# Output head interleaved with the last down-projection, its accumulator moved to another PSUM tensor, and a minimum matmul width on the tensor engine

A Trainium2 kernel in raw Bass, reviewed for correctness before it was run.

## The reference

~~~python
import numpy as np
import jax
import jax.numpy as jnp
def _softmax(x, axis=-1):
    return jax.nn.softmax(x, axis=axis)
def _gelu(x):
    return jax.nn.gelu(x, approximate=True)
def _silu(x):
    return jax.nn.silu(x)
def _sigmoid(x):
    return jax.nn.sigmoid(x)
def _layernorm(x, axis=-1, eps=1e-05):
    m = jnp.mean(x, axis=axis, keepdims=True)
    v = jnp.var(x, axis=axis, keepdims=True)
    return (x - m) / jnp.sqrt(v + eps)
def _scatter_add(tgt, idx, src, axis=0):
    return tgt.at[idx].add(src)
def _segment_sum(src, seg, n):
    return jax.ops.segment_sum(src, seg, n)
kernel_name = 'mk_rec_standalone_d1_rec_r8_518ced'
def setup_inputs(seed: int=0):
    np.random.seed(seed)
    _w = jnp.asarray
    def _rec_inputs():
        import jax
        import jax.numpy as jnp
        _rk = jax.random.key(seed)
        r_x = jax.random.randint(jax.random.fold_in(_rk, 1), (2048, 26, 8), 0, 125000, jnp.int32)
        return r_x
    r_x = _rec_inputs()
    def _L0_rec_setup():
        import jax, jax.numpy as jnp
        import numpy as np
        V = 125000
        D = 64
        F = 26
        L = 8
        B = 512
        IN_DIM = F * D
        HIDDENS = (1024, 1024, 512)
        key = jax.random.key(seed)
        ks = jax.random.split(key, 4 + 4 * len(HIDDENS))
        inp = {}
        inp['x'] = jax.random.randint(ks[0], (B, F, L), 0, V, dtype=jnp.int64)
        inp['emb_table'] = jax.random.normal(ks[1], (V, D), dtype=jnp.float32) * 0.01
        ki = 2
        for i, h in enumerate(HIDDENS):
            inp[f'w1_{i}'] = jax.random.normal(ks[ki], (IN_DIM, h), dtype=jnp.float32) * 0.02
            inp[f'b1_{i}'] = jnp.zeros((h,), dtype=jnp.float32)
            inp[f'w2_{i}'] = jax.random.normal(ks[ki + 1], (h, IN_DIM), dtype=jnp.float32) * 0.02
            inp[f'b2_{i}'] = jnp.zeros((IN_DIM,), dtype=jnp.float32)
            ki += 2
        inp['lin_w'] = jax.random.normal(ks[ki], (IN_DIM, 1), dtype=jnp.float32) * 0.02
        inp['lin_b'] = jnp.zeros((1,), dtype=jnp.float32)
        return inp
    _L0_rec_all = _L0_rec_setup()
    _L0_rec_in = {k: v for k, v in _L0_rec_all.items() if k in ('emb_table', 'w1_0', 'b1_0', 'w2_0', 'b2_0', 'w1_1', 'b1_1', 'w2_1', 'b2_1', 'w1_2', 'b1_2', 'w2_2', 'b2_2', 'lin_w', 'lin_b')}
    del _L0_rec_all
    return {'r_x': r_x, 'L0_rec_emb_table': _L0_rec_in['emb_table'], 'L0_rec_w1_0': _L0_rec_in['w1_0'], 'L0_rec_b1_0': _L0_rec_in['b1_0'], 'L0_rec_w2_0': _L0_rec_in['w2_0'], 'L0_rec_b2_0': _L0_rec_in['b2_0'], 'L0_rec_w1_1': _L0_rec_in['w1_1'], 'L0_rec_b1_1': _L0_rec_in['b1_1'], 'L0_rec_w2_1': _L0_rec_in['w2_1'], 'L0_rec_b2_1': _L0_rec_in['b2_1'], 'L0_rec_w1_2': _L0_rec_in['w1_2'], 'L0_rec_b1_2': _L0_rec_in['b1_2'], 'L0_rec_w2_2': _L0_rec_in['w2_2'], 'L0_rec_b2_2': _L0_rec_in['b2_2'], 'L0_rec_lin_w': _L0_rec_in['lin_w'], 'L0_rec_lin_b': _L0_rec_in['lin_b']}
def reference(r_x, L0_rec_emb_table, L0_rec_w1_0, L0_rec_b1_0, L0_rec_w2_0, L0_rec_b2_0, L0_rec_w1_1, L0_rec_b1_1, L0_rec_w2_1, L0_rec_b2_1, L0_rec_w1_2, L0_rec_b1_2, L0_rec_w2_2, L0_rec_b2_2, L0_rec_lin_w, L0_rec_lin_b):
    import jax
    import jax.numpy as jnp
    def _L0_rec_ref(x, emb_table, w1_0, b1_0, w2_0, b2_0, w1_1, b1_1, w2_1, b2_1, w1_2, b1_2, w2_2, b2_2, lin_w, lin_b):
        import jax, jax.numpy as jnp
        import numpy as np
        V = 125000
        D = 64
        F = 26
        L = 8
        B = 512
        IN_DIM = F * D
        HIDDENS = (1024, 1024, 512)
        pooled = emb_table[x].sum(axis=2)
        feat = pooled.reshape(x.shape[0], -1)
        for w1, b1, w2, b2 in ((w1_0, b1_0, w2_0, b2_0), (w1_1, b1_1, w2_1, b2_1), (w1_2, b1_2, w2_2, b2_2)):
            h = jax.nn.relu(feat @ w1 + b1)
            feat = jax.nn.relu(h @ w2 + b2 + feat)
        return jax.nn.sigmoid(feat @ lin_w + lin_b)
    y = _L0_rec_ref(r_x, L0_rec_emb_table, L0_rec_w1_0, L0_rec_b1_0, L0_rec_w2_0, L0_rec_b2_0, L0_rec_w1_1, L0_rec_b1_1, L0_rec_w2_1, L0_rec_b2_1, L0_rec_w1_2, L0_rec_b1_2, L0_rec_w2_2, L0_rec_b2_2, L0_rec_lin_w, L0_rec_lin_b)
    return y
_drawn_inputs = setup_inputs
def setup_inputs(seed=0):
    import zlib
    import numpy as np
    out = dict(_drawn_inputs(seed))
    spreads = {'L0_rec_b1_0': (0.0, 0.8),
     'L0_rec_b2_0': (0.0, 0.427),
     'L0_rec_b1_1': (0.0, 0.8),
     'L0_rec_b2_1': (0.0, 0.8),
     'L0_rec_b1_2': (0.0, 2.0),
     'L0_rec_b2_2': (0.0, 2.0)}
    factors = {'L0_rec_emb_table': 8.0,
     'L0_rec_w1_0': 8.0,
     'L0_rec_w2_0': 7.998,
     'L0_rec_w1_1': 8.0,
     'L0_rec_w1_2': 6.839,
     'L0_rec_w2_2': 3.446}
    for name, (base, spread) in spreads.items():
        noise = np.random.default_rng([zlib.crc32(name.encode()), seed]).standard_normal(out[name].shape)
        drawn = base * np.exp(spread * noise) if base else spread * noise
        out[name] = jnp.asarray(drawn.astype(out[name].dtype))
    for name, factor in factors.items():
        out[name] = (out[name] * factor).astype(out[name].dtype)
    return out
~~~

## The kernel before

This version passed the check below.

~~~python
import concourse.bass as bass
from concourse import mybir
from contextlib import ExitStack
def build_rec(nc, r_x, table, w1s, b1s, w2s, b2s, lin_w, lin_b, out):
    F32 = mybir.dt.float32
    ALU = mybir.AluOpType
    ACT = mybir.ActivationFunctionType
    AX_X = mybir.AxisListType.X
    P = 128
    BATCH, FIELDS, BAG = r_x.shape
    DIM = table.shape[1]
    FEATS = FIELDS * DIM
    CHUNKS = FEATS // P
    FPC = P // DIM
    BLOCKS = len(w1s)
    HC = [w.shape[1] // P for w in w1s]
    HMAX = max(HC)
    HALF = P // 2
    WIDE, NARROW, SMALL = 4, 2, 1
    UNITS = WIDE * HALF // P
    SMALL_PASSES = 2
    WIDE_PASSES = (BATCH // HALF - NARROW - SMALL_PASSES * SMALL) // WIDE
    PASSES = WIDE_PASSES + 1 + SMALL_PASSES
    SLOTS = CHUNKS
    WSLOTS = 4
    assert FEATS % P == 0 and DIM == HALF and FPC == 2
    assert (WIDE_PASSES * WIDE + NARROW + SMALL_PASSES * SMALL) * HALF == BATCH
    IDX_HALF = (CHUNKS + 1) // 2
    matrices = [w for pair in zip(w1s, w2s) for w in pair]
    ROWS = [w.shape[0] // P for w in matrices]
    COLS = [w.shape[1] // P for w in matrices]
    PIECES = []
    for i, (rs, cs) in enumerate(zip(ROWS, COLS)):
        r_cut, c_cut = (rs + 1) // 2, (cs + 1) // 2
        PIECES += ([(i, 0, r_cut, 0, cs), (i, r_cut, rs, 0, cs)] if i == 0 else
                   [(i, 0, rs, 0, c_cut), (i, 0, rs, c_cut, cs)])
    PIECE_COUNT = len(PIECES)
    assert PIECE_COUNT % WSLOTS == 0
    WSIZE = max((r1 - r0) * (c1 - c0) * P for _, r0, r1, c0, c1 in PIECES)
    HID = sum(HC)
    RES = BLOCKS * CHUNKS
    HID0 = [sum(HC[:i]) for i in range(BLOCKS)]
    VEC = [b.shape[0] // P for b in b1s + b2s] + [CHUNKS]
    VEC0 = [sum(VEC[:i]) for i in range(len(VEC))]
    NVEC = sum(VEC)
    VEC_DMAS = len(VEC) + 1
    OUT0 = [sum(COLS[1:i]) for i in range(2 * BLOCKS + 1)]
    HEAD_BANK = OUT0[2 * BLOCKS] % 2
    assert (OUT0[2 * BLOCKS] + 1) % 2 == 0
    def rounds_before(p, fills, each):
        if fills == WIDE:
            return p * (WIDE * each)
        if fills == NARROW:
            return p * (NARROW * each) + WIDE_PASSES * (WIDE - NARROW) * each
        return p * each + (WIDE_PASSES * (WIDE - SMALL) + NARROW - SMALL) * each
    def fill_order(fills):
        return [(g, r) for g in range(CHUNKS) for r in range(fills)]
    LATER = sum(r * c for r, c in list(zip(ROWS, COLS))[1:])
    def fills_due(blocks, fills):
        return blocks * 19 * fills // (WIDE * LATER)
    ctx = ExitStack()
    with ctx:
        def sb(name, shape, dt=F32):
            return ctx.enter_context(nc.sbuf_tensor(name, shape, dt))
        def pb(name, shape):
            return ctx.enter_context(nc.psum_tensor(name, shape, F32))
        def sem(name):
            return ctx.enter_context(nc.semaphore(name))
        weights = sb("weights", [P, WSLOTS, WSIZE])
        idx_a = sb("idx_a", [P, UNITS, IDX_HALF * FPC * BAG], r_x.dtype)
        idx_b = sb("idx_b", [P, UNITS, (CHUNKS - IDX_HALF) * FPC * BAG], r_x.dtype)
        rows = sb("rows", [P, SLOTS, BAG * DIM])
        pooled = sb("pooled", [P, CHUNKS, UNITS, P])
        feat = sb("feat", [P, CHUNKS, UNITS * P])
        hidden = sb("hidden", [P, HMAX, UNITS * P])
        presum = sb("presum", [P, 2, UNITS * P])
        ident = sb("ident", [P, P])
        vec_rows = sb("vec_rows", [NVEC, P])
        vecs = sb("vecs", [P, NVEC])
        head_bias = sb("head_bias", [1, 1])
        prob = sb("prob", [1, UNITS * P])
        BANK = 512
        PER_BANK = BANK // (UNITS * P)
        first_sum = pb("first_sum", [P, HC[0], UNITS * P])
        turned = pb("turned", [P, 2, BANK])
        sums = pb("sums", [P, 2, BANK])
        vec_rows_loaded = sem("vec_rows_loaded")
        vecs_turned = sem("vecs_turned")
        vecs_ready = sem("vecs_ready")
        ident_zeroed = sem("ident_zeroed")
        ident_ready = sem("ident_ready")
        idx_a_loaded = sem("idx_a_loaded")
        idx_b_loaded = sem("idx_b_loaded")
        rows_landed = [sem(f"rows_landed_{s}") for s in range(SLOTS)]
        fills_begun = sem("fills_begun")
        chunks_begun = sem("chunks_begun")
        fills_pooled = sem("fills_pooled")
        chunks_turned = sem("chunks_turned")
        feat_copied = sem("feat_copied")
        weight_landed = [sem(f"weight_landed_{s}") for s in range(WSLOTS)]
        first_piece_used = sem("first_piece_used")
        hidden_summed = sem("hidden_summed")
        hidden_ready = sem("hidden_ready")
        feat_summed = sem("feat_summed")
        residual_added = sem("residual_added")
        feat_ready = sem("feat_ready")
        logit_summed = sem("logit_summed")
        prob_ready = sem("prob_ready")
        prob_stored = sem("prob_stored")
        def block_of(j, k, m):
            _, r0, _, c0, c1 = PIECES[j]
            at = ((k - r0) * (c1 - c0) + m - c0) * P
            return weights[:, j % WSLOTS, at:at + P]
        block = ctx.enter_context(nc.Block())
        @block.gpsimd
        def _(pool):
            nc.gpsimd.memset(ident[:, :], 0.0).then_inc(ident_zeroed, 1)
            pool.wait_ge(ident_zeroed, 1)
            nc.gpsimd.affine_select(out=ident[:, :], in_=ident[:, :], compare_op=ALU.not_equal,
                                    fill=1.0, base=0, pattern=[[-1, P]],
                                    channel_multiplier=1).then_inc(ident_ready, 1)
            def gather(p, fills):
                for n, (g, r) in enumerate(fill_order(fills)):
                    if (g, r) == (0, 0):
                        pool.wait_ge(idx_a_loaded, p * 32 + 32)
                    if (g, r) == (IDX_HALF, 0):
                        pool.wait_ge(idx_b_loaded, p * 32 + 32)
                    idx, g0 = (idx_a, 0) if g < IDX_HALF else (idx_b, IDX_HALF)
                    if fills == SMALL:
                        u, col = 0, (g - g0) * BAG
                    else:
                        u, col = r // FPC, ((g - g0) * FPC + r % FPC) * BAG
                    s = n % SLOTS
                    pool.wait_ge(fills_pooled, rounds_before(p, fills, SLOTS) + (n + 1))
                    pool.sem_inc(fills_begun, 1)
                    for b in range(BAG):
                        pool.indirect_dma_start(
                            out=rows[:, s, b * DIM:(b + 1) * DIM], out_offset=None, in_=table,
                            in_offset=bass.IndirectOffsetOnAxis(ap=idx[:, u, col + b:col + b + 1], axis=0),
                        ).then_inc(rows_landed[s], 16)
            with pool.Fori(0, WIDE_PASSES) as p:
                gather(p, WIDE)
            gather(WIDE_PASSES, NARROW)
            with pool.Fori(WIDE_PASSES + 1, PASSES) as p:
                gather(p, SMALL)
        @block.vector
        def _(dve):
            dve.sem_inc(fills_pooled, SLOTS)
            def sum_bags(p, fills, start, end):
                for n in range(start, end):
                    g, r = fill_order(fills)[n]
                    if r == 0:
                        dve.wait_ge(chunks_turned, p * CHUNKS + (g + 1))
                    dve.wait_ge(rows_landed[n % SLOTS],
                                rounds_before(p, fills, BAG * 16) + (n // SLOTS + 1) * BAG * 16)
                    parts = ([(slice(0, HALF), slice(f * HALF, (f + 1) * HALF), 0, f) for f in range(FPC)]
                             if fills == SMALL else [(slice(0, P), slice(0, P), r // FPC, r % FPC)])
                    for to, of, u, f in parts:
                        last = nc.vector.tensor_reduce(
                            out=pooled[to, g, u, f * DIM:(f + 1) * DIM],
                            in_=rows[of, n % SLOTS, :].rearrange("p (b d) -> p d b", b=BAG),
                            axis=AX_X, op=ALU.add)
                    last.then_inc(fills_pooled, 1)
            def one_pass(p, fills, early, after, after_fills):
                sum_bags(p, fills, early, fills * CHUNKS)
                N = fills * HALF
                blocks = done = 0
                for i in range(BLOCKS):
                    if i:
                        blocks += ROWS[2 * i] * COLS[2 * i]
                    for m in range(CHUNKS):
                        n = i * CHUNKS + m
                        dve.wait_ge(feat_summed, p * RES + (n + 1))
                        if n >= 2:
                            dve.wait_ge(feat_ready, p * RES + (n - 1))
                        col = VEC0[BLOCKS + i] + m
                        nc.vector.scalar_tensor_tensor(
                            out=presum[:, n % 2, 0:N], in0=sums[:, (OUT0[2 * i + 1] + m) % 2, 0:N],
                            scalar=vecs[:, col:col + 1], in1=feat[:, m, 0:N],
                            op0=ALU.add, op1=ALU.add).then_inc(residual_added, 1)
                        blocks += ROWS[2 * i + 1]
                        if after is not None:
                            due = fills_due(blocks, fills)
                            sum_bags(after, after_fills, done, due)
                            done = due
            dve.wait_ge(vecs_turned, 1)
            nc.vector.tensor_copy(vecs[:, :], sums[:, 0, 0:NVEC]).then_inc(vecs_ready, 1)
            dve.wait_ge(vecs_ready, 1)
            early = {f: fills_due(LATER, f) for f in (WIDE, NARROW, SMALL)}
            sum_bags(0, WIDE, 0, early[WIDE])
            with dve.Fori(0, WIDE_PASSES - 1) as p:
                one_pass(p, WIDE, early[WIDE], p + 1, WIDE)
            one_pass(WIDE_PASSES - 1, WIDE, early[WIDE], WIDE_PASSES, NARROW)
            one_pass(WIDE_PASSES, NARROW, early[WIDE], WIDE_PASSES + 1, SMALL)
            assert SMALL_PASSES == 2
            one_pass(PASSES - 2, SMALL, early[NARROW], PASSES - 1, SMALL)
            one_pass(PASSES - 1, SMALL, early[SMALL], None, None)
        @block.tensor
        def _(pe):
            pe.sem_inc(chunks_turned, CHUNKS)
            pe.wait_ge(ident_ready, 1)
            pe.wait_ge(vec_rows_loaded, VEC_DMAS * 16)
            nc.tensor.transpose(sums[:, 0, 0:NVEC], vec_rows[:, :],
                                ident[0:NVEC, 0:NVEC]).then_inc(vecs_turned, 1)
            pe.wait_ge(vecs_ready, 1)
            def piece_landed(p, j):
                pe.wait_ge(weight_landed[j % WSLOTS], p * (PIECE_COUNT // WSLOTS * 16) + (j // WSLOTS + 1) * 16)
            def turn(p, fills, k):
                pe.wait_ge(fills_pooled, rounds_before(p, fills, SLOTS) + (SLOTS + (k + 1) * fills))
                if fills == SMALL:
                    pe.sem_inc(chunks_begun, 1)
                W = min(fills * HALF, P)
                for u in range(fills * HALF // W):
                    last = nc.tensor.transpose(turned[:, k % 2, u * W:(u + 1) * W],
                                               pooled[0:W, k, u, :], ident[0:W, 0:W])
                last.then_inc(chunks_turned, 1)
            def first_matrix(p, fills):
                N = fills * HALF
                turn(p, fills, 0)
                for k in range(CHUNKS):
                    if k + 1 < CHUNKS - 1:
                        turn(p, fills, k + 1)
                    if k == CHUNKS - 1:
                        turn(p, fills, k)
                    pe.wait_ge(feat_copied, p * CHUNKS + (k + 1))
                    j = 0 if k < PIECES[1][1] else 1
                    if k == PIECES[j][1]:
                        piece_landed(p, j)
                    for m in range(HC[0]):
                        last = nc.tensor.matmul(
                            first_sum[:, m, 0:N], block_of(j, k, m), feat[:, k, 0:N],
                            start=(k == 0 and m % PER_BANK == 0), stop=(k == CHUNKS - 1),
                            skip_group_check=True)
                        if k == CHUNKS - 1 and m % PER_BANK == PER_BANK - 1:
                            last.then_inc(hidden_summed, PER_BANK)
                    if k == PIECES[0][2] - 1:
                        last.then_inc(first_piece_used, 1)
            def later_matrix(p, fills, i):
                N = fills * HALF
                blk, down = i // 2, i % 2
                if down:
                    inputs, ready, before = hidden, hidden_ready, p * HID + HID0[blk]
                    own, own_before, done = residual_added, p * RES + blk * CHUNKS, feat_summed
                else:
                    inputs, ready, before = feat, feat_ready, p * RES + (blk - 1) * CHUNKS
                    own, own_before, done = hidden_ready, p * HID + HID0[blk], hidden_summed
                emptied = hidden_ready if down else residual_added
                for j in (2 * i, 2 * i + 1):
                    piece_landed(p, j)
                    for m in range(PIECES[j][3], PIECES[j][4]):
                        if m >= 2:
                            pe.wait_ge(own, own_before + (m - 1))
                        elif i > 1 and m == 0:
                            pe.wait_ge(emptied, before + (ROWS[i] - 1))
                        bank = (OUT0[i] + m) % 2
                        for k in range(ROWS[i]):
                            if m == 0:
                                pe.wait_ge(ready, before + (k + 1))
                            last = nc.tensor.matmul(sums[:, bank, 0:N], block_of(j, k, m),
                                                    inputs[:, k, 0:N], start=(k == 0),
                                                    stop=(k == ROWS[i] - 1))
                        last.then_inc(done, 1)
            def head(p, fills):
                N = fills * HALF
                pe.wait_ge(residual_added, p * RES + (RES - 1))
                for k in range(CHUNKS):
                    pe.wait_ge(feat_ready, p * RES + (RES - CHUNKS + k + 1))
                    col = VEC0[-1] + k
                    last = nc.tensor.matmul(sums[0:1, HEAD_BANK, 0:N], vecs[:, col:col + 1],
                                            feat[:, k, 0:N], start=(k == 0), stop=(k == CHUNKS - 1))
                last.then_inc(logit_summed, 1)
            def one_pass(p, fills):
                first_matrix(p, fills)
                for i in range(1, 2 * BLOCKS):
                    later_matrix(p, fills, i)
                head(p, fills)
            with pe.Fori(0, WIDE_PASSES) as p:
                one_pass(p, WIDE)
            one_pass(WIDE_PASSES, NARROW)
            with pe.Fori(WIDE_PASSES + 1, PASSES) as p:
                one_pass(p, SMALL)
        @block.scalar
        def _(act):
            for n, v in enumerate(b1s + b2s + [lin_w.rearrange("n o -> (n o)")]):
                act.dma_start(vec_rows[VEC0[n]:VEC0[n] + VEC[n], :],
                              v.rearrange("(k p) -> k p", p=P)).then_inc(vec_rows_loaded, 16)
            act.dma_start(head_bias[:, :], lin_b.rearrange("(a b) -> a b", a=1)).then_inc(vec_rows_loaded, 16)
            act.wait_ge(vec_rows_loaded, VEC_DMAS * 16)
            act.wait_ge(vecs_ready, 1)
            def relus(p, fills, i):
                N = fills * HALF
                blk, down = i // 2, i % 2
                for m in range(COLS[i]):
                    if down:
                        n = blk * CHUNKS + m
                        act.wait_ge(residual_added, p * RES + (n + 1))
                        nc.scalar.activation(feat[:, m, 0:N], presum[:, n % 2, 0:N],
                                             ACT.Relu).then_inc(feat_ready, 1)
                    else:
                        act.wait_ge(hidden_summed, p * HID + (HID0[blk] + m + 1))
                        source = sums[:, (OUT0[i] + m) % 2, 0:N] if i else first_sum[:, m, 0:N]
                        col = VEC0[blk] + m
                        nc.scalar.activation(hidden[:, m, 0:N], source, ACT.Relu,
                                             bias=vecs[:, col:col + 1]).then_inc(hidden_ready, 1)
            def one_pass(p, fills):
                N = fills * HALF
                for k in range(CHUNKS):
                    act.wait_ge(chunks_turned, p * CHUNKS + (CHUNKS + k + 1))
                    nc.scalar.copy(feat[:, k, 0:N], turned[:, k % 2, 0:N]).then_inc(feat_copied, 1)
                for i in range(2 * BLOCKS):
                    relus(p, fills, i)
                act.wait_ge(logit_summed, p + 1)
                nc.scalar.activation(prob[:, 0:N], sums[0:1, HEAD_BANK, 0:N], ACT.Sigmoid,
                                     bias=head_bias[:, :]).then_inc(prob_ready, 1)
                act.wait_ge(prob_ready, p + 1)
                act.dma_start(out.rearrange("n o -> o n")[:, bass.ds(rounds_before(p, fills, HALF), N)],
                              prob[:, 0:N]).then_inc(prob_stored, 16)
                act.wait_ge(prob_stored, p * 16 + 16)
            with act.Fori(0, WIDE_PASSES) as p:
                one_pass(p, WIDE)
            one_pass(WIDE_PASSES, NARROW)
            with act.Fori(WIDE_PASSES + 1, PASSES) as p:
                one_pass(p, SMALL)
        @block.sync
        def _(sp):
            def load_idx(p, fills, part):
                tile, done, g0, g1 = ((idx_a, idx_a_loaded, 0, IDX_HALF),
                                      (idx_b, idx_b_loaded, IDX_HALF, CHUNKS))[part]
                n = rounds_before(p, fills, HALF)
                for h in range(2):
                    if fills == SMALL:
                        to = tile[h * HALF:(h + 1) * HALF, 0, 0:(g1 - g0) * BAG].rearrange(
                            "s (g b) -> s g b", b=BAG)
                        of = r_x.rearrange("n (g f) b -> n f g b", f=FPC)[bass.ds(n, HALF), h, g0:g1, :]
                    else:
                        w = fills * HALF // 2
                        to = tile[:, h, :] if fills == WIDE else tile[h * w:(h + 1) * w, 0, :]
                        of = r_x.rearrange("n f b -> n (f b)")[bass.ds(n + h * w, w),
                                                                g0 * FPC * BAG:g1 * FPC * BAG]
                    sp.dma_start(to, of).then_inc(done, 16)
            def load_piece(j):
                i, r0, r1, c0, c1 = PIECES[j]
                to = weights[:, j % WSLOTS, 0:(r1 - r0) * (c1 - c0) * P]
                sp.dma_start(to.rearrange("p (k c) -> p k c", k=r1 - r0),
                             matrices[i].rearrange("(k p) c -> p k c", p=P)[:, r0:r1, c0 * P:c1 * P]
                             ).then_inc(weight_landed[j % WSLOTS], 16)
            def piece_used(p, j):
                i, c1 = PIECES[j][0], PIECES[j][4]
                if j == 0:
                    sp.wait_ge(first_piece_used, p + 1)
                elif i % 2:
                    sp.wait_ge(feat_summed, p * RES + (i // 2 * CHUNKS + c1))
                else:
                    sp.wait_ge(hidden_summed, p * HID + (HID0[i // 2] + c1))
            def one_pass(p, fills, after, after_fills):
                pooled_before = rounds_before(p, fills, SLOTS) + SLOTS
                for j in range(PIECE_COUNT):
                    if j == 0 and after is not None:
                        sp.wait_ge(fills_pooled, pooled_before + IDX_HALF * fills)
                        load_idx(after, after_fills, 0)
                    if j == 1 and after is not None:
                        sp.wait_ge(fills_pooled, pooled_before + CHUNKS * fills)
                        load_idx(after, after_fills, 1)
                    if j + WSLOTS < PIECE_COUNT or after is not None:
                        piece_used(p, j)
                        load_piece((j + WSLOTS) % PIECE_COUNT)
            load_idx(0, WIDE, 0)
            load_idx(0, WIDE, 1)
            for j in range(WSLOTS):
                load_piece(j)
            with sp.Fori(0, WIDE_PASSES - 1) as p:
                one_pass(p, WIDE, p + 1, WIDE)
            one_pass(WIDE_PASSES - 1, WIDE, WIDE_PASSES, NARROW)
            one_pass(WIDE_PASSES, NARROW, WIDE_PASSES + 1, SMALL)
            one_pass(PASSES - 2, SMALL, PASSES - 1, SMALL)
            one_pass(PASSES - 1, SMALL, None, None)
_INS = ["r_x", "emb_table", "w1_0", "b1_0", "w2_0", "b2_0", "w1_1", "b1_1", "w2_1", "b2_1",
        "w1_2", "b1_2", "w2_2", "b2_2", "lin_w", "lin_b"]
def kernel(**inputs):
    import numpy as np
    import concourse.bacc as bacc
    from concourse.bass_utils import run_bass_kernel_spmd
    nc = bacc.Bacc("TRN2", target_bir_lowering=False, num_devices=1)
    arrays, aps = {}, {}
    for name in _INS:
        a = np.ascontiguousarray(inputs[name if name == "r_x" else f"L0_rec_{name}"])
        arrays[f"in_{name}"] = a
        aps[name] = nc.dram_tensor(f"in_{name}", a.shape, mybir.dt.from_np(a.dtype),
                                   kind="ExternalInput").ap()
    out = nc.dram_tensor("out_0", (arrays["in_r_x"].shape[0], 1), mybir.dt.float32,
                         kind="ExternalOutput").ap()
    build_rec(nc, aps["r_x"], aps["emb_table"],
              [aps[f"w1_{i}"] for i in range(3)], [aps[f"b1_{i}"] for i in range(3)],
              [aps[f"w2_{i}"] for i in range(3)], [aps[f"b2_{i}"] for i in range(3)],
              aps["lin_w"], aps["lin_b"], out)
    return run_bass_kernel_spmd(nc, [arrays], core_ids=[0]).results[0]["out_0"]
~~~

## The change

The head used to run as a separate phase after the last residual block, so the tensor engine waited there for the last ReLUs. It is now issued one chunk at a time inside the last down-projection, two output chunks behind it, and accumulates in `first_sum`, which is idle by then, so `sums` is left to the ping-pong of the block matmuls. Matmuls in the 64-sample passes are widened to 96 columns. The extra columns stream leftover values, and no later step uses the results.

~~~diff
--- before.py
+++ after.py
@@ -43,11 +43,9 @@
     VEC = [b.shape[0] // P for b in b1s + b2s] + [CHUNKS]
     VEC0 = [sum(VEC[:i]) for i in range(len(VEC))]
     NVEC = sum(VEC)
     VEC_DMAS = len(VEC) + 1
-    OUT0 = [sum(COLS[1:i]) for i in range(2 * BLOCKS + 1)]
-    HEAD_BANK = OUT0[2 * BLOCKS] % 2
-    assert (OUT0[2 * BLOCKS] + 1) % 2 == 0
+    OUT0 = [sum(COLS[1:i]) for i in range(2 * BLOCKS)]
     def rounds_before(p, fills, each):
         if fills == WIDE:
             return p * (WIDE * each)
         if fills == NARROW:
@@ -196,8 +194,10 @@
             one_pass(PASSES - 2, SMALL, early[NARROW], PASSES - 1, SMALL)
             one_pass(PASSES - 1, SMALL, early[SMALL], None, None)
         @block.tensor
         def _(pe):
+            LEAST = 96
+            HEAD_LAG = 2
             pe.sem_inc(chunks_turned, CHUNKS)
             pe.wait_ge(ident_ready, 1)
             pe.wait_ge(vec_rows_loaded, VEC_DMAS * 16)
             nc.tensor.transpose(sums[:, 0, 0:NVEC], vec_rows[:, :],
@@ -214,9 +214,9 @@
                     last = nc.tensor.transpose(turned[:, k % 2, u * W:(u + 1) * W],
                                                pooled[0:W, k, u, :], ident[0:W, 0:W])
                 last.then_inc(chunks_turned, 1)
             def first_matrix(p, fills):
-                N = fills * HALF
+                N = max(fills * HALF, LEAST)
                 turn(p, fills, 0)
                 for k in range(CHUNKS):
                     if k + 1 < CHUNKS - 1:
                         turn(p, fills, k + 1)
@@ -235,9 +235,9 @@
                             last.then_inc(hidden_summed, PER_BANK)
                     if k == PIECES[0][2] - 1:
                         last.then_inc(first_piece_used, 1)
             def later_matrix(p, fills, i):
-                N = fills * HALF
+                N = max(fills * HALF, LEAST)
                 blk, down = i // 2, i % 2
                 if down:
                     inputs, ready, before = hidden, hidden_ready, p * HID + HID0[blk]
                     own, own_before, done = residual_added, p * RES + blk * CHUNKS, feat_summed
@@ -259,22 +259,24 @@
                             last = nc.tensor.matmul(sums[:, bank, 0:N], block_of(j, k, m),
                                                     inputs[:, k, 0:N], start=(k == 0),
                                                     stop=(k == ROWS[i] - 1))
                         last.then_inc(done, 1)
-            def head(p, fills):
-                N = fills * HALF
-                pe.wait_ge(residual_added, p * RES + (RES - 1))
-                for k in range(CHUNKS):
-                    pe.wait_ge(feat_ready, p * RES + (RES - CHUNKS + k + 1))
-                    col = VEC0[-1] + k
-                    last = nc.tensor.matmul(sums[0:1, HEAD_BANK, 0:N], vecs[:, col:col + 1],
-                                            feat[:, k, 0:N], start=(k == 0), stop=(k == CHUNKS - 1))
-                last.then_inc(logit_summed, 1)
+                        if i == 2 * BLOCKS - 1 and m >= HEAD_LAG:
+                            head(p, fills, m - HEAD_LAG)
+            def head(p, fills, k):
+                N = max(fills * HALF, LEAST)
+                pe.wait_ge(feat_ready, p * RES + (RES - CHUNKS + k + 1))
+                col = VEC0[-1] + k
+                last = nc.tensor.matmul(first_sum[0:1, 0, 0:N], vecs[:, col:col + 1],
+                                        feat[:, k, 0:N], start=(k == 0), stop=(k == CHUNKS - 1))
+                if k == CHUNKS - 1:
+                    last.then_inc(logit_summed, 1)
             def one_pass(p, fills):
                 first_matrix(p, fills)
                 for i in range(1, 2 * BLOCKS):
                     later_matrix(p, fills, i)
-                head(p, fills)
+                for k in range(CHUNKS - HEAD_LAG, CHUNKS):
+                    head(p, fills, k)
             with pe.Fori(0, WIDE_PASSES) as p:
                 one_pass(p, WIDE)
             one_pass(WIDE_PASSES, NARROW)
             with pe.Fori(WIDE_PASSES + 1, PASSES) as p:
@@ -309,9 +311,9 @@
                     nc.scalar.copy(feat[:, k, 0:N], turned[:, k % 2, 0:N]).then_inc(feat_copied, 1)
                 for i in range(2 * BLOCKS):
                     relus(p, fills, i)
                 act.wait_ge(logit_summed, p + 1)
-                nc.scalar.activation(prob[:, 0:N], sums[0:1, HEAD_BANK, 0:N], ACT.Sigmoid,
+                nc.scalar.activation(prob[:, 0:N], first_sum[0:1, 0, 0:N], ACT.Sigmoid,
                                      bias=head_bias[:, :]).then_inc(prob_ready, 1)
                 act.wait_ge(prob_ready, p + 1)
                 act.dma_start(out.rearrange("n o -> o n")[:, bass.ds(rounds_before(p, fills, HALF), N)],
                               prob[:, 0:N]).then_inc(prob_stored, 16)
~~~

## The check

The check is the build for the chip, then a run in the instruction-level simulator with its race detector on. The run must end, and the outputs must be finite and agree with the reference within bounds. The ways it can end:

A. it passes
B. a data race: two accesses to the same memory (SBUF, PSUM or DRAM) that nothing orders, a PSUM bank conflict among them
C. a semaphore race: a wait that different increments can meet, or an increment or clear that is not ordered with a wait and can change what the wait sees
D. deadlock or hang: instructions wait on each other for ever, whether the build finds the cycle, the simulator stops, or the run times out
E. NaN or inf turns up in an output or on the way
F. wrong values: finite, but they differ from the reference by more than the check allows
G. a read of memory that was never written or still holds another tile's data, or an access out of bounds
H. the build refuses the kernel: no space, an operand or instruction that the hardware rules do not allow, or a check of the builder such as low-precision accumulation
I. the chip stops the program with an error

## The review, before the run

Constants: CHUNKS 13, HC [8, 8, 4], RES 39, HID 20. There are seven wide passes (N 256), one narrow pass (128) and two small passes (64, now 96 on PE). COLS[1:] is [13, 8, 13, 4, 13], so OUT0 is [0, 0, 13, 21, 34, 38].

**Head accumulator, `first_sum[0:1, 0, 0:N]`.** This is bank 0 of `first_sum`, which chunks m=0 and m=1 of the first matrix share.
- Earlier readers are ACT's block-0 ReLUs. At i=1, m=0, PE waits `hidden_ready` up to `before + 8`, so all eight reads end long before i=5.
- The sigmoid reads after `logit_summed >= p + 1`. That is incremented only by the k=12 matmul, once per pass.
- The next pass overwrites the bank only after `feat_copied >= (p+1)*13 + 1`. ACT issues that copy after `act.wait_ge(prob_ready, p + 1)`, so the sigmoid read is ordered first. The earlier `turn` calls write only `turned`.

**Written bits.** The head group stays open while groups in `sums` start and stop. The Trainium skill's page "PSUM — Partial Sum Buffer" limits a start to the 2 KiB bank and the quadrants it writes. `first_sum` takes four banks, and `turned` and `sums` take two each, so no `sums` start touches the head. In the next pass, `start=(k == 0 and m % PER_BANK == 0)` writes 128 partitions and clears the head's bits. The head does not pass `skip_group_check`, but nothing else starts in its bank while it is open.

**Head count and order.** Heads inside i=5 run at m=2..12, giving k=0..10. `one_pass` then adds k=11 and 12. That is 13 heads, with start at k=0 and stop plus increment at k=12.

**`sums` ping-pong after losing the head's slot.** A pass now has 51 groups, an odd number. The last (38+12) uses bank 0, and the next pass also begins in bank 0 (i=1, m=0), where neither explicit emptied wait applies. This place deserves the least trust.
- The old wait `residual_added >= RES - 1` is gone.
- `head(12)` waits `feat_ready >= p*39 + 39`. ACT issues that ReLU after `residual_added >= p*39 + 39`, so DVE's reads n=37 and n=38 are finished before PE enters the next pass.
- Within i=5, m>=2 still waits `own_before + (m - 1)`, which frees m-2.
- DVE and ACT use the same OUT0 formula, and no use of `HEAD_BANK` or `OUT0[6]` remains.

**Deadlock.** `head(m-2)` needs `feat_ready` of chunk m-2, which needs DVE's residual m-2. PE already waited for that residual before group m, and ACT's ReLU needs nothing further. The next-pass bag sums that DVE interleaves need turns from this pass's first matrix and gathers whose index loads follow only earlier progress. No cycle arises.

**Columns 64:96 in small passes.**
- `feat`: every chunk was written 128 wide by the narrow pass's last ReLUs, and PE waited for all of them in its heads.
- `hidden`: chunks 0..3 come from narrow i=4 and chunks 4..7 from narrow i=2. PE waited for both, in i=5 and i=3.
- Nothing writes these columns in the small passes, so there is neither an unwritten read nor a race. The values are old finite activations, each result column depends only on its own moving column, and ACT and DVE read only 0:64.
- 96 columns fit a 256-column slot, so m=0 and m=1 do not overlap.

**`feat` reuse.** ACT copies over `feat` in the next pass only after `logit_summed`, which follows every head read. In i=5 the block matmuls read `hidden`, not `feat`, and the ReLU of chunk m precedes the head read of m through `feat_ready`.

**Other checks.** `piece_used` still counts `feat_summed` and `hidden_summed`, which keep one increment per output chunk (two per bank in the first matrix). The weights do not depend on the head. Its terms are added in the same order in fp32, so the numerics stay the same.

Chances: A 0.91, B 0.03, C 0.01, D 0.01, E 0.01, F 0.01, G 0.01, H 0.01, I 0.00.

Forecast: A.

## The result

The version passed the check.

## Which parts matter

Each of these was run through the same check:

- the change without its part at lines 47 to 49 (from `OUT0 = [sum(COLS[1:i]) for i in range(2 * BLOCKS + 1)]`) of the kernel before: passed the check

## Why

The printed runs show that the version passes, and that it also passes with lines 47 to 49 left as they were. In that run `OUT0` has a seventh entry, 51, `HEAD_BANK` is 1, and the assertion on 52 holds. Nothing in the changed code reads that entry or `HEAD_BANK`, and entries 0 to 5 are the same. Those lines are therefore cleanup. The rest below is read from the code. No other part was run alone.

**The open head group.** The head now accumulates across 13 matmuls while groups of the last matrix start and stop in both banks of `sums`. It survives because it sits in `first_sum[0:1, 0, 0:N]`, a different bank. The Trainium skill's page "PSUM — Partial Sum Buffer" says that a start clears the written bits of its own 2 KiB bank, in the quadrants it writes. If the accumulator had stayed in `sums`, a block group with `start=(k == 0)` in that bank would have overwritten the partial logit (not run).

**Reuse of `first_sum` bank 0.** Block 0's ReLU reads end before the head begins, because matrix 1 waits at m=0 for `ready` up to `before + 8`. The sigmoid waits for `logit_summed >= p + 1`, which only the k=12 head increments. The next pass cannot start in the bank until `feat_copied` reaches `(p + 1) * 13 + 1`. ACT issues that copy after `act.wait_ge(prob_ready, p + 1)`.

**Reuse of `sums` between passes.** The head used to take bank 1 and to wait for `residual_added` at `RES - 1`. Now the last block group is in bank (38+12) % 2 = 0, and the next pass's matrix 1 begins at bank 0. For i=1, neither m=0 nor m=1 has a wait for an emptied bank. The first wait that covers both is `pe.wait_ge(feat_ready, p * RES + (RES - CHUNKS + k + 1))`. At k=12 it asks for p*39+39. ACT runs that ReLU only after `residual_added` reaches p*39+39, so DVE's reads for residuals 37 and 38 are over. The next pass's waits for `feat_copied` cover both a second time, because ACT issues those copies after that ReLU. Without the wait in the k=12 head, that second chain would still order `sums`, but the head's own read of `feat` chunk 12 would be unordered (not run).

**The count of heads.** Inside the last matrix, `m >= HEAD_LAG` gives k=0 to 10. The loop in `one_pass` gives 11 and 12. Both use `HEAD_LAG`. A tail that stopped before k=12 would leave ACT waiting for `logit_summed` for ever (not run).

**No new cycle.** Before group m, PE has already waited for `own_before + (m - 1)`, which is the residual of chunk m-2. The head of chunk m-2 adds only a wait for ACT's ReLU of that chunk, and that ReLU needs nothing from a later group.

**Columns 64 to 95.** In the small passes PE reads 96 columns while ACT writes 64. The narrow pass has written 128 columns of every `feat` chunk and every `hidden` chunk (4 to 7 in matrix 2, 0 to 3 again in matrix 4). PE waited for those writes through `feat_ready` and `hidden_ready`. Each output column depends on one moving column, and DVE and ACT read only `0:N` with their own N of 64. If small passes came first, these columns would be unwritten memory (not run).

The runs do not show whether the lag of 2 or the width of 96 changes the time.

## On a chip

The pass settles order and values in the simulator, but no run shown measured time, so the benefit of the interleaved head and of the wider matmuls on a chip is open. That the open head group keeps its sum beside starts in other banks rests on the skill page "PSUM — Partial Sum Buffer", which reports that behaviour as measured on trn2; no chip run of this kernel is shown.

## The review in hindsight

The forecast of A was right. The deciding step was the one on the `sums` ping-pong. The review counted 51 groups in a pass, saw that the last group and the next pass's first both use bank 0, and noted that the old wait at `RES - 1` was gone. It then closed the gap with a number: "`head(12)` waits `feat_ready >= p*39 + 39`", which ACT can only meet after DVE's reads 37 and 38. The next pass's `feat_copied` waits give the same order; the review did not use them here.

The other useful step was tracing the columns past 64 back to the pass that wrote them, separately for `feat`, for `hidden` chunks 0 to 3 and for chunks 4 to 7. A check of `feat` and of matrix 4's output alone would have left chunks 4 to 7 of `hidden` open, since matrix 4 writes only four chunks.

Its remark that no use of `HEAD_BANK` or `OUT0[6]` remains agrees with the run in which lines 47 to 49 were kept. One small gap is that it named only m=0 of matrix 1 as lacking an explicit wait; m=1 lacks one too. Its argument covers that case, because it includes read 37 in bank 1.

## What to carry to other kernels

When a step is taken out of a two-bank rotation, recount the groups per pass and find which wait now frees each bank at the pass boundary; a wait written for another purpose may be the one that does it. When an accumulation is spread among other groups, give it a bank where no other group starts while it is open. When an engine reads wider than the current pass writes, find the earlier write of every extra column in every chunk, and confirm that later readers stay within the valid width.
